# A change to a kernel

A Trainium2 kernel in raw Bass. Each change is traced through the code before it is run; then its result is given, and at the end why.

## The inputs

The reference program's inputs, by name, type and shape:

~~~text
x: float32 [32, 64, 128]
ctx_1024: float32 [32, 64, 128]
L0_xattn_Wq: float32 [128, 128]
L0_xattn_bq: float32 [128]
L0_xattn_Wk: float32 [128, 128]
L0_xattn_bk: float32 [128]
L0_xattn_Wv: float32 [128, 128]
L0_xattn_bv: float32 [128]
L0_xattn_Wo: float32 [128, 128]
L0_xattn_bo: float32 [128]
L0_ffn_w_gate: float32 [128, 8]
L0_ffn_w_g: float32 [8, 128, 176]
L0_ffn_w_u: float32 [8, 128, 176]
L0_ffn_w_d: float32 [8, 176, 128]
L1_xattn_Wq: float32 [128, 128]
L1_xattn_bq: float32 [128]
L1_xattn_Wk: float32 [128, 128]
L1_xattn_bk: float32 [128]
L1_xattn_Wv: float32 [128, 128]
L1_xattn_bv: float32 [128]
L1_xattn_Wo: float32 [128, 128]
L1_xattn_bo: float32 [128]
L1_ffn_gate_w: float32 [128, 8]
L1_ffn_W1: float32 [8, 128, 512]
L1_ffn_b1: float32 [8, 512]
L1_ffn_W2: float32 [8, 512, 128]
L1_ffn_b2: float32 [8, 128]
~~~

## The kernel

This version passes the check below. Parts that the changes do not touch are left out, as marked.

~~~python
from contextlib import ExitStack
import numpy as np
import concourse.bass as bass
from concourse import mybir
F32 = mybir.dt.float32
F16 = mybir.dt.float16
BF16 = mybir.dt.bfloat16
U32 = mybir.dt.uint32
ALU = mybir.AluOpType
ACT = mybir.ActivationFunctionType
AX = mybir.AxisListType
P = 128
# ... lines 13 to 17 left out
PAIRS = HEADS // 2
QUADS = 4
QUAD = HEADS // QUADS
HALF = HEADS * SEQ // 2
VW = HD + 1
EXPERTS = 8
M0 = 176
M1 = 512
HID0 = EXPERTS * M0
STEPS0 = HID0 // P
STEPS1 = M1 // P
G = 4
EPS = 1e-5
WSCALE = 1024.0
ASCALE = 16.0
HI_ROW, LO_ROW, HI2_ROW = 0, 32, 64
def positive_wait(eng, sem, value):
    if not isinstance(value, int) or value > 0:
        eng.wait_ge(sem, value)
def build(nc, a, out):
    tokens = a["x"].shape[0] * a["x"].shape[1]
    TILES = tokens // P
    GROUPS = TILES // G
    GT = G * P
    with ExitStack() as ctx:
# ... lines 43 to 47 left out
        mv = sb("mean_var", [P, TILES, 2], F32)
# ... lines 49 to 64 left out
        cols = sb("cols", [P, P], F32)
        N_B1 = EXPERTS * STEPS1
        bias16 = sb("bias16", [P, 6], F32)
        bv_cols = sb("bv_cols", [P, 2, 2, 64], F16)
# ... lines 69 to 74 left out
        identb = sb("identb", [P, P], BF16)
        minus_ones = sb("minus_ones", [P, HALF], BF16)
# ... lines 77 to 94 left out
        w_stage0 = [w12_flat[:, :].bitcast(F32)[:, n * HID0:(n + 1) * HID0] for n in range(3)]
# ... lines 96 to 109 left out
        pT = carve([2, 2, PAIRS, P], F16)
        p_f = carve([2, 4 * P], F32)
        mx = carve([2, HEADS], F32)
        m_cols = carve([2, P], BF16)
        m_T = carve([2, P], BF16)
# ... lines 115 to 117 left out
        ones_raw = p_f[:, 0, 0:HALF // 2].bitcast(F16)
# ... lines 119 to 138 left out
        comb16 = carve([TILES, P], F16)
        ps = ctx.enter_context(nc.psum_tensor("ps", [P, 8, 512], F32))
        half_bank = [ps[:, b, :].bitcast(F16) for b in range(8)]
# ... lines 142 to 148 stand in the diff
        A = sems("s_half s_ps mx mh ml mt_ps mt fold ex p_ps p_hi p_f p_lo p_lop o_ps rd on ot_ps ot_hi ot_lo y_ps res", "_a")
        F = [sems("xh xt_ps xt_hi xt_lo lg_ps lg top idx ex pr oh cb c16 ct_ps ct_a ct_d "
                  "up act hi lo down res " + ("t1 gt", "b1 b2_ps b2_r")[l], f"_f{l}") for l in range(2)]
        w_in = [a["L0_ffn_w_g"].rearrange("e d m -> d e m"), a["L0_ffn_w_u"].rearrange("e d m -> d e m"),
                a["L0_ffn_w_d"].rearrange("e m d -> (e m) d").rearrange("(j p) d -> p j d", p=P)]
        w_out = [wg, wu, wd]
# ... lines 155 to 160 stand in the diff
        W_NAMES = [f"L{l}_xattn_W{n}" for l in range(2) for n in "qkvo"]
        def alive(t):
            return not isinstance(t, int) or 0 <= t < TILES
        def value_parts(j, h2):
            rows = slice(64 * h2, 64 * h2 + 64)
# ... lines 166 to 170 left out
        def _(sp):
# ... lines 172 to 202 left out
            sp.wait_ge(s["zero"], 4)
            sp.wait_ge(s["ones"], 6)
            place_keys(0, 0)
            for c in range(3):
                sp.dma_start(w_stage0[c].rearrange("p (a b) -> p a b", b=w_in[c].shape[2]), w_in[c]).then_inc(s["ch0_in"], 16)
            sp.dma_start(iota8[:, :], a["iota8"]).then_inc(s["cst"], 16)
            sp.dma_start(expert_rows[:, :], a["expert_rows"]).then_inc(s["cst"], 16)
            def load_chunk(c):
                sp.dma_start(w_stage[:, c % 2, :].rearrange("p (a b) -> p a b", b=chunks[c].shape[2]),
                             chunks[c]).then_inc((s["ch_in0"], s["ch_in1"])[c % 2], 16)
            load_chunk(0)
# ... lines 214 to 220 stand in the diff
            for g in range(GROUPS):
                sp.wait_ge(F[1]["res"], (EXPERTS - 1) * GROUPS + g + 1)
                sp.dma_start(out_dram[:, G * g:G * (g + 1), :], x[:, G * g:G * (g + 1), :]).then_inc(s["out_d"], 16)
            sp.wait_ge(s["out_d"], 16 * GROUPS)
        @block.scalar
        def _(act):
            act.wait_ge(s["ones"], 1)
# ... lines 228 to 230 left out
            def weights_high(l):
                act.wait_ge(s["wt_ps"], l + 1)
                nc.scalar.activation(wq32[:, l, :], ps[:, 6 + l, 0:P], ACT.Copy, scale=ASCALE).then_inc(s["wt_hi"], 1)
                nc.scalar.activation(wT[:, 0, 4 * l + 1:4 * l + 4, :], ps[:, 6 + l, P:4 * P].rearrange("p (a b) -> p a b", a=3),
                                     ACT.Copy, scale=ASCALE).then_inc(s["wt_hi"], 1)
            def keys_high(l, g):
                n = GROUPS * l + g
                act.wait_ge(KV["k_ps"], n + 1)
                nc.scalar.activation(k_T[:, 0, g * GT:(g + 1) * GT], ps[:, 2 + g % 2, :], ACT.Identity,
                                     bias=bias16[:, 3 * l + 1:3 * l + 2]).then_inc(KV["k_hi"], 1)
            def values_high(l, j):
                act.wait_ge(KV["v_ps"], 2 * GROUPS * l + j + 1)
# ... lines 243 to 259 stand in the diff
                    T = TILES * l + t
                    if alive(t + 1):
                        act.wait_ge(q["p_ps"], 2 * T + 3)
# ... lines 263 to 290 stand in the diff
                    step(t)
            def routing_high(q, g):
                act.wait_ge(q["xt_ps"], g + 1)
                nc.scalar.activation(xTa[:, 0, g * GT:(g + 1) * GT], ps[:, xta_bank[g], :], ACT.Copy).then_inc(q["xt_hi"], 1)
            def routing(l):
                q = F[l]
# ... lines 297 to 303 left out
            def experts0():
                q = F[0]
                with act.Fori(0, GROUPS // 2) as i:
                    for k in range(2 * STEPS0 + 1):
                        n = 2 * STEPS0 * i + k
                        if k < 2 * STEPS0:
# ... lines 310 to 312 left out
                            nc.scalar.activation(act_f[:, k % 4, :], ps[:, k % 2, :], ACT.Silu,
                                                 scale=1 / WSCALE).then_inc(q["act"], 1)
# ... lines 315 to 325 left out
            def experts1():
                q = F[1]
                K = GROUPS * STEPS1
                def expert(e):
                    nc.scalar.activation(b1_now[:, :], b1_col[:, e, :], ACT.Copy).then_inc(q["b1"], 1)
                    act.wait_ge(q["b1"], e + 1)
                    for k in range(K):
# ... lines 333 to 335 left out
                        nc.scalar.activation(act_f[:, k % 4, :], ps[:, k % 4, :], ACT.Gelu,
                                             bias=b1_now[:, k % STEPS1:k % STEPS1 + 1], scale=1 / WSCALE).then_inc(q["act"], 1)
                        act.wait_ge(q["act"], n + 1)
                        positive_wait(act, q["down"], n - 3)
                        nc.scalar.activation(hid[:, k % 4, 0, :], act_f[:, k % 4, :], ACT.Copy).then_inc(q["hi"], 1)
# ... lines 341 to 343 left out
            weights_high(0)
            act.wait_ge(s["col_ps"], 1)
            nc.scalar.activation(cols[:, :], ps[:, 5, 0:P], ACT.Copy)
# ... lines 347 to 369 stand in the diff
        @block.gpsimd
        def _(pool):
            nc.gpsimd.memset(minus_half[:, :], -0.5).then_inc(s["zero"], 1)
            nc.gpsimd.memset(vals_flat[:, :].bitcast(F32), 0.0).then_inc(s["zero"], 1)
            nc.gpsimd.memset(bv_cols[:, :, :, :].rearrange("p l i c -> p (l i c)").bitcast(F32), 0.0).then_inc(s["zero"], 1)
            nc.gpsimd.memset(keys[:, 1, :, :].rearrange("p j k -> p (j k)").bitcast(F32), 0.0).then_inc(s["zero"], 1)
            nc.gpsimd.memset(comb16.rearrange("p t c -> p (t c)").bitcast(F32), 0.0).then_inc(s["zero"], 1)
            def rstds(t, width, n, slot=0):
                pool.wait_ge(s["agg"], n + width)
                nc.gpsimd.tensor_tensor(mv[:, bass.ds(t, width), :], mv_now[:, slot:slot + width, :],
                                        zero_eps[:, :].unsqueeze(1).broadcast_to([P, width, 2]), ALU.add).then_inc(s["ag"], width)
                pool.wait_ge(s["ag"], n + width)
                nc.gpsimd.tensor_tensor(rstd[:, bass.ds(t, width)], mv[:, bass.ds(t, width), 1:2].rearrange("p a o -> p (a o)"),
                                        minus_half[:, 0:1].broadcast_to([P, width]), ALU.pow).then_inc(s["rs"], width)
            def queries_normalise(l, g):
                positive_wait(pool, KV["xt_ps"], GROUPS * l + g - 1)
                pool.wait_ge(s["rs"], 2 * l * TILES + G * (g + 1))
                for t in range(G * g, G * g + G):
                    nc.gpsimd.tensor_scalar(fx[:, g % 2, (t % G) * P:(t % G + 1) * P], x[:, t, :], mv[:, t, 0:1], rstd[:, t:t + 1],
                                            ALU.subtract, ALU.mult).then_inc(KV["xh"], 1)
            def attention(l):
                q = A
                def step(t):
                    T = TILES * l + t
                    if alive(t + 1):
                        pool.wait_ge(q["p_f"], T + 2)
                        pool.wait_ge(q["p_hi"], 2 * T + 4)
# ... lines 397 to 405 stand in the diff
            for g in range(GROUPS):
                rstds(G * g, G, G * g)
                queries_normalise(0, g)
            attention(0)
            pool.wait_ge(s["rs"], 2 * TILES)
            q = F[0]
# ... lines 412 to 425 left out
        def _(dve):
            def carry_wait():
                nc.vector.tensor_copy(wait_carrier[:, 1:2], wait_carrier[:, 0:1])
            def spread(t, slot):
                nc.vector.bn_stats(stats[:, slot, :], x[:, t, :]).then_inc(s["st"], 1)
            def mean_var(slot):
                nc.vector.bn_aggr(mv_now[:, slot, :], stats[:, slot, :]).then_inc(s["agg"], 1)
# ... lines 433 to 442 left out
            def weights_low(l):
                dve.wait_ge(s["wt_hi"], 2 * l + 2)
                nc.vector.scalar_tensor_tensor(wT[:, 1, 4 * l + 1:4 * l + 4, :].rearrange("p a b -> p (a b)"), ps[:, 6 + l, P:4 * P], ASCALE,
                                               wT[:, 0, 4 * l + 1:4 * l + 4, :].rearrange("p a b -> p (a b)"),
                                               ALU.mult, ALU.subtract).then_inc(s["wt_lo"], 1)
            def value_bias_columns():
                for l in range(2):
                    nc.vector.tensor_copy(bv_cols[:, l, 0, 0:64:32], bias16[:, 3 * l + 2:3 * l + 3].broadcast_to([P, 2])).then_inc(s["bv"], 1)
                dve.wait_ge(s["bv"], 2)
                for l in range(2):
                    nc.vector.tensor_tensor(bv_cols[:, l, 1, 0:64:32], bias16[:, 3 * l + 2:3 * l + 3].broadcast_to([P, 2]), bv_cols[:, l, 0, 0:64:32],
                                            ALU.subtract).then_inc(s["bv"], 1)
            def output_bias():
# ... lines 456 to 462 stand in the diff
                dve.wait_ge(s["bo"], 4)
                nc.vector.tensor_tensor(bias_rows[32:33, :, :], bias_sum[32:33, :, :], bias_hi[32:33, :, :], ALU.subtract).then_inc(s["bo"], 1)
            def group_statistics(g):
                dve.wait_ge((s["ld_x0"], s["ld_x1"], s["ld_x2"], s["ld_x3"])[g], 16)
                positive_wait(dve, s["agg"], G * g)
                for t in range(G):
                    spread(G * g + t, t)
                dve.wait_ge(s["st"], G * g + G)
                positive_wait(dve, s["ag"], G * g)
                for t in range(G):
                    mean_var(t)
            weights_low(0)
            dve.wait_ge(s["zero"], 2)
            for h2 in range(2):
                r = slice(64 * h2, 64 * h2 + 64)
                nc.vector.memset(vals[r, 0, :, :, :, h2, HD:VW].rearrange("p t b a o -> p (t b a) o"), 1.0).then_inc(s["ones"], 1)
# ... lines 479 to 485 stand in the diff
                nc.vector.tensor_scalar(b2_hi[r, :], b2_raw[r, :], WSCALE, None, ALU.mult).then_inc(s["small_hi"], 1)
                for l in range(2):
                    nc.vector.tensor_scalar(gate_w[:, l, 0, :], gate_raw[:, l, :], WSCALE, None, ALU.mult).then_inc(s["small_hi"], 1)
                dve.wait_ge(s["small_hi"], 5)
                nc.vector.scalar_tensor_tensor(b2_rows[r, :], b2_raw[r, :], WSCALE, b2_hi[r, :], ALU.mult, ALU.subtract).then_inc(s["small_lo"], 1)
                for l in range(2):
                    nc.vector.scalar_tensor_tensor(gate_w[:, l, 1, :], gate_raw[:, l, :], WSCALE, gate_w[:, l, 0, :],
                                                   ALU.mult, ALU.subtract).then_inc(s["small_lo"], 1)
            def keys_low(l, g):
                dve.wait_ge(KV["k_hi"], GROUPS * l + g + 1)
                r = slice(g * GT, (g + 1) * GT)
                nc.vector.scalar_tensor_tensor(k_T[:, 1, r], ps[:, 2 + g % 2, :], bias16[:, 3 * l + 1:3 * l + 2], k_T[:, 0, r],
                                               ALU.add, ALU.subtract).then_inc(KV["k_lo"], 1)
            def values_low(l, j):
                for h2 in range(2):
                    dve.wait_ge(KV["v_hi"], 4 * GROUPS * l + 2 * j + h2 + 1)
                    hi, lo, f = value_parts(j, h2)
                    nc.vector.tensor_tensor(lo, f, hi, ALU.subtract).then_inc(KV["v_lo"], 1)
            def queries_low(l, g):
                dve.wait_ge(KV["q_hi"], GROUPS * l + g + 1)
                r = slice(g * GT, (g + 1) * GT)
                nc.vector.scalar_tensor_tensor(q_T[:, 1, r], ps[:, 7, :], bias16[:, 3 * l:3 * l + 1], q_T[:, 0, r],
                                               ALU.add, ALU.subtract).then_inc(KV["q_lo"], 1)
            def attention(l):
# ... lines 510 to 515 stand in the diff
                    if alive(t - 1):
                        dve.wait_ge(q["o_ps"], T)
                        o = ps[:, 6, 0:PAIRS * PER_TILE * 2 * VW].rearrange("p (a b h v) -> p a b h v", b=2, h=2, v=VW)
                        nc.vector.reciprocal(rden[:, u, :].rearrange("p (a h) -> p a h", h=2), o[:, :, 0, :, HD]).then_inc(q["rd"], 1)
                        dve.wait_ge(q["rd"], T)
                        positive_wait(dve, q["ot_ps"], T - 2)
                        for b in range(PER_TILE):
                            rows = slice(64 * b, 64 * b + 64)
                            nc.vector.tensor_tensor(
                                o_n[rows, u, :].rearrange("p (a h v) -> p a h v", h=2, v=HD), o[rows, :, b, :, 0:HD],
                                rden[rows, u, :].rearrange("p (a h o) -> p a h o", h=2, o=1).broadcast_to([64, PAIRS, 2, HD]),
                                ALU.mult).then_inc(q["on"], 1)
                    if alive(t + 1):
                        dve.wait_ge(q["p_hi"], 2 * T + 3)
# ... lines 530 to 535 stand in the diff
                        nc.vector.tensor_tensor(oT[:, u, 1, :], ps[:, 7, 0:P], oT[:, u, 0, :], ALU.subtract).then_inc(q["ot_lo"], 1)
                    if alive(t + 3):
                        v = (t + 3) % 2
# ... lines 539 to 543 left out
                        positive_wait(dve, q["mt_ps"], T + 2)
                        m4 = mx[:, v, :].rearrange("p (n j) -> p n j", n=QUADS)
                        m_hi, m_lo = (m_cols[:, v, :].rearrange("p (n c j) -> p n c j", n=QUADS, j=QUAD)[:, :, c, :] for c in range(2))
                        nc.vector.tensor_copy(m_hi, m4).then_inc(q["mh"], 1)
                    if alive(t - 1):
                        dve.wait_ge(q["y_ps"], T)
                        nc.vector.scalar_tensor_tensor(x[:, t - 1, :], ps[:, 7, P:2 * P], inv, x[:, t - 1, :], ALU.mult, ALU.add).then_inc(q["res"], 1)
# ... lines 551 to 565 stand in the diff
                        low(F[l], LOW.index(t))
                    if t in NORMALISE:
# ... lines 568 to 576 stand in the diff
                normalise(l, GROUPS - 1)
                rank(q, GROUPS - 2)
                low(q, GROUPS - 1)
# ... lines 580 to 635 left out
            def experts0():
                q = F[0]
                nc.vector.memset(wait_carrier[:, :], 0.0).then_inc(q["res"], 1)
                with dve.Fori(0, GROUPS // 2) as i:
                    for k in range(2 * STEPS0):
                        n = 2 * STEPS0 * i + k
                        dve.wait_ge(q["act"], n + 1)
                        nc.vector.scalar_tensor_tensor(act_f[:, k % 4, :], ps[:, 2 + k % 2, :], 1 / WSCALE, act_f[:, k % 4, :],
                                                       ALU.mult, ALU.mult).then_inc(q["t1"], 1)
                        dve.wait_ge(q["t1"], n + 1)
                        if k >= 4:
                            dve.wait_ge(q["lo"], n - 3)
                        nc.vector.tensor_tensor(gated[:, k % 4, :], ps[:, 4 + k % 2, :], act_f[:, k % 4, :], ALU.mult).then_inc(q["gt"], 1)
# ... lines 649 to 655 stand in the diff
                        if k == STEPS0 + 4:
                            residual0(i, 0)
                    residual0(i, 1)
            def residual0(i, half):
                q = F[0]
                gi = 2 * i + half
                dve.wait_ge(q["down"], 2 * STEPS0 * i + STEPS0 * (half + 1))
                nc.vector.scalar_tensor_tensor(
                    x[:, bass.ds(8 * i + 4 * half, G), :].rearrange("p t d -> p (t d)"), ps[:, 6 + half, :], 1 / WSCALE,
                    x[:, bass.ds(8 * i + 4 * half, G), :].rearrange("p t d -> p (t d)"), ALU.mult, ALU.add).then_inc(q["res"], 1)
# ... lines 666 to 706 left out
            def accumulate(e, g, done):
                q = F[1]
                dve.wait_ge(q["down"], STEPS1 * done)
                for t in range(G):
# ... lines 711 to 732 stand in the diff
            for g in range(GROUPS):
# ... lines 734 to 740 stand in the diff
        @block.tensor
        def _(pe):
            def three(dst, lhs, rhs, start=True, stop=True, **kw):
                pe.matmul(dst, lhs[0], rhs[0], start=start, stop=False, **kw)
                pe.matmul(dst, lhs[0], rhs[1], start=False, stop=False, **kw)
                return pe.matmul(dst, lhs[1], rhs[0], start=False, stop=stop, **kw)
            pe.wait_ge(s["ids"], 16)
            def transpose_weights(l):
                pe.wait_ge((s["ld_w0"], s["ld_w1"])[l], 16 * 4)
                for n in range(4):
                    mm = pe.transpose(ps[:, 6 + l, n * P:(n + 1) * P], w_raw[:, 4 * l + n, :], ident[:, :])
                mm.then_inc(s["wt_ps"], 1)
            def W(l, which):
                n = 4 * l + "qkvo".index(which)
                return wT[:, 0, n, :], wT[:, 1, n, :]
            def transpose_context(g):
                pe.wait_ge((s["ld_c0"], s["ld_c1"], s["ld_c2"], s["ld_c3"])[g], 16)
                positive_wait(pe, s["ct_lo"], g - 1)
                for n in range(G):
                    mm = pe.transpose(ps[:, g % 2, n * P:(n + 1) * P], ctx_raw[:, G * g + n, :], ident[:, :])
                mm.then_inc(s["ct_ps"], 1)
            def project_keys(l, g):
# ... lines 763 to 765 left out
                r = slice(g * GT, (g + 1) * GT)
                three(ps[:, 2 + g % 2, :], W(l, "k"), (ctx_T[:, 0, r], ctx_T[:, 1, r])).then_inc(KV["k_ps"], 1)
            def project_values(l, j):
                wv = W(l, "v")
                positive_wait(pe, KV["v_lo"], 4 * GROUPS * l + 2 * j - 2)
                if l == 0 and j == 1:
                    pe.wait_ge(s["cols"], 1)
                for n in range(4):
                    c = [ctx_T[:, i, (4 * j + n) * SEQ:(4 * j + n + 1) * SEQ] for i in range(2)]
                    for ci, wi in ((0, 0), (0, 1), (1, 0)):
                        for h2 in range(2):
# ... lines 777 to 789 stand in the diff
            def output_bias():
# ... lines 791 to 803 stand in the diff
                    if alive(t + 1):
                        for h in range(2):
                            pe.wait_ge(q["ex"], 2 * T + 3 + h)
                            positive_wait(pe, (q["p_lo"], q["p_f"])[h], T + 1)
                            for n in range(4):
# ... lines 809 to 814 stand in the diff
                            pe.wait_ge(KV["kd0"], 16 * QUADS * QUAD * (l + 1))
                        else:
                            pe.wait_ge(KV["kd1"], 16 * QUADS * QUAD * (l + 1))
                        positive_wait(pe, q["ex"], 2 * T + 4)
                        scores(t + 3, v, 0).then_inc(q["s_half"], 1)
                    if alive(t - 1):
                        pe.wait_ge(q["on"], 2 * T)
                        pe.wait_ge(q["mt"], min(T + 3, TILES * (l + 1)))
                        positive_wait(pe, q["res"], T - 1)
                        pe.transpose(ps[:, 7, 0:P], o_n[:, (t - 1) % 2, :], ident[:, :]).then_inc(q["ot_ps"], 1)
                    if alive(t + 2):
                        v = t % 2
                        pe.wait_ge(q["mt"], T + 3)
                        for h in range(2):
                            r = slice(64 * h, 64 * h + 64)
                            pe.matmul(ps[:, 2 * v + h, :], m_T[r, v, :], minus_ones[r, :], start=False, stop=True,
                                      skip_group_check=True).then_inc(q["fold"], 1)
                    if alive(t + 3):
                        pe.wait_ge(q["s_half"], T + 4)
                        scores(t + 3, (t + 3) % 2, 1).then_inc(q["s_ps"], 1)
                    if alive(t - 1):
                        pe.wait_ge(q["ot_lo"], T)
                        dst = ps[:, 7, P:2 * P]
                        three(dst, (oT[:, (t - 1) % 2, 0, :], oT[:, (t - 1) % 2, 1, :]), W(l, "o"), stop=False)
                        pe.matmul(dst, two_rows[:, :], bias_rows[:, l, :], start=False, stop=True).then_inc(q["y_ps"], 1)
                    if alive(t):
                        pe.wait_ge(q["p_hi"], 2 * T + 2)
# ... lines 842 to 857 stand in the diff
                        group_logits(l, LOGITS.index(t))
                def scores(t, v, odd):
                    for first, i in ((0, 0), (0, 1), (2, 0), (0, 2), (2, 1), (2, 2)):
                        n = first + odd
                        rows = slice(32 * n, 32 * n + 32)
                        qi, ki = ((0, 0), (0, 1), (1, 0))[i]
                        for b in range(PER_TILE):
                            tok = slice(P * t + SEQ * b, P * t + SEQ * b + SEQ)
                            mm = pe.matmul(ps[64 * b:64 * b + 64, 2 * v + n // 2, HALF // 2 * odd:HALF // 2 * (odd + 1)].rearrange("p (j k) -> p j k", j=QUAD),
# ... lines 867 to 870 left out
            def transpose_group(l, g):
# ... lines 872 to 876 left out
                for k in range(G):
                    pe.wait_ge(q["xh"], G * g + k + 1)
                    mm = pe.transpose(ps[:, xta_bank[g], k * P:(k + 1) * P], fx[:, g % 2, k * P:(k + 1) * P], ident[:, :])
                mm.then_inc(q["xt_ps"], 1)
            def group_logits(l, g):
# ... lines 882 to 890 left out
                for t in range(G * g, G * g + G):
                    r = slice(t * P, (t + 1) * P)
                    mm = three(ps[:, logit_bank[g % 2], t * EXPERTS:(t + 1) * EXPERTS], (xTa[:, 0, r], xTa[:, 1, r]),
                               (gate_w[:, l, 0, :], gate_w[:, l, 1, :]))
                mm.then_inc(q["lg_ps"], 1)
            def routing(l):
# ... lines 897 to 902 left out
                for t in range(TILES):
                    c = (t % 8) * P
                    mm = pe.transpose(half_bank[6 + t // 8][:, c:c + P], comb16[:, t, :], ident16[:, :])
                    if t % 8 == 7:
                        mm.then_inc(q["ct_ps"], 1)
            def down(dst, h, w, first, last):
                for t in range(G):
                    r = slice(t * P, (t + 1) * P)
                    mm = three(dst[:, r], (h[:, 0, r], h[:, 1, r]), w, start=first and t == 0, stop=last, skip_group_check=True)
# ... lines 912 to 918 stand in the diff
                    for k in range(K + LAG):
                        if k < K:
                            n = K * i + k
                            f = slice((k % STEPS0) * P, (k % STEPS0 + 1) * P)
# ... lines 923 to 926 left out
                            three(ps[:, k % 2, :], (wg[:, 0, f], wg[:, 1, f]), xs)
                            three(ps[:, 2 + k % 2, :], (wu[:, 0, f], wu[:, 1, f]), xs)
# ... lines 929 to 942 left out
            def up(e, k, n):
                q = F[1]
                g, f = divmod(k, STEPS1)
                fs = slice(f * P, (f + 1) * P)
                r = slice(g * GT, (g + 1) * GT)
                positive_wait(pe, q["act"], n - 3)
# ... lines 949 to 955 stand in the diff
                q = F[1]
                def output_biases(g):
                    if g >= 2:
                        pe.wait_ge(q["b2_r"], g - 1)
                    for t in range(G):
                        r = slice((G * g + t) * P, (G * g + t + 1) * P)
                        mm = pe.matmul(ps[:, 6 + g % 2, t * P:(t + 1) * P], combT[:, r], b2_rows[:, :], start=True, stop=True)
                    mm.then_inc(q["b2_ps"], 1)
                def expert(e, ahead):
                    for k in range(K1):
# ... lines 966 to 973 left out
                        if f == 0:
                            positive_wait(pe, q["res"], GROUPS * e + (g - 1))
# ... lines 976 to 979 left out
                with pe.Fori(1, EXPERTS - 1) as e:
                    expert(e, True)
                expert(EXPERTS - 1, False)
# ... lines 983 to 1008 stand in the diff
def constants():
    rows = np.zeros((P, HID0), np.float16)
    for r in (HI_ROW, LO_ROW):
        rows[r + np.arange(HID0) // M0, np.arange(HID0)] = 1
# ... lines 1013 to 1016 left out
    return {"minus_ones": minus, "ident": np.eye(P, dtype=np.float32), "expert_rows": rows, "two_rows": two,
# ... lines 1018 to 1031 left out
~~~

## The check

Each version is built for the chip and then run in the instruction-level simulator with its race detector on. The run must end, and the outputs must be finite and agree with the reference within bounds. A version can fail by a data race, a semaphore race, a deadlock, NaN or inf, wrong values, a read of memory that it has not written, or a refusal by the build. The simulator fills memory that was never written with NaN and refuses most reads of bytes that still belong to an earlier tile.

## Change 1, to the kernel above

~~~diff
--- before.py
+++ after.py
@@ -142,7 +142,7 @@
         m_bank = ps[:, 7, 2 * P:2 * P + P // 2].bitcast(BF16)
         xta_bank = (0, 1, 0, 1)
         logit_bank = (3, 4)
-        NORMALISE, TRANSPOSE, HIGH, LOW, LOGITS, RANK = (11, 12, 14), (13, 14, 15), (13, 14, 15), (13, 14, 15), (14, 15, 16), (15, 16)
+        NORMALISE, TRANSPOSE, HIGH, LOW, LOGITS, RANK = (11, 12, 15), (13, 14, 16), (13, 14, 16), (13, 14, 16), (14, 15, 16), (15, 16)
         s = sems("ld_x0 ld_x1 ld_x2 ld_x3 ld_c0 ld_c1 ld_c2 ld_c3 ld_w0 ld_w1 ld_k ld_s col_ps cols ids ones wt_ps wt_hi wt_lo ct_ps ct_hi ct_lo "
                  "small_hi small_lo zero st agg ag rs out_d ch0_in ch_in0 ch_in1 ch_hi ch_lo cst bv bo_ps bo")
         KV = sems("k_ps k_hi k_lo v_ps v_hi v_lo kd0 kd1 xh xt_ps xt q_ps q_hi q_lo", "_kv")
@@ -155,6 +155,8 @@
         chunks = [a["L1_ffn_W1"][e:e + 2].rearrange("e d f -> d e f") for e in range(0, EXPERTS, 2)]
         chunks += [a["L1_ffn_W2"][e:e + 2].rearrange("e (j p) d -> p (e j) d", p=P) for e in range(0, EXPERTS, 2)]
         CHUNK_STEPS = (2, 7, 12, 17)
+        PIECE_STEPS = (1, 3, 5, 7, 9, 11)
+        PIECES = len(PIECE_STEPS)
         x_dram = a["x"].rearrange("b s d -> (b s) d").rearrange("(t p) d -> p t d", p=P)
         c_dram = a["ctx_1024"].rearrange("b s d -> (b s) d").rearrange("(t p) d -> p t d", p=P)
         out_dram = out.rearrange("b s d -> (b s) d").rearrange("(t p) d -> p t d", p=P)
@@ -214,7 +216,7 @@
             load_chunk(1)
             place_keys(0, 1)
             for c in range(2, len(chunks)):
-                sp.wait_ge(s["ch_lo"], 3 + 2 * (c - 1))
+                sp.wait_ge(s["ch_lo"], PIECES + 2 * (c - 1))
                 load_chunk(c)
             place_keys(1, 0)
             place_keys(1, 1)
@@ -243,17 +245,20 @@
                 for h2 in range(2):
                     hi, lo, f = value_parts(j, h2)
                     nc.scalar.activation(hi, f, ACT.Copy).then_inc(KV["v_hi"], 1)
-            def queries_high(l, g):
+            def turned_queries(l, g):
                 n = GROUPS * l + g
                 act.wait_ge(KV["xt_ps"], n + 1)
                 positive_wait(act, KV["q_ps"], n - 1)
                 nc.scalar.activation(xT32[:, g % 2, :], ps[:, 6, :], ACT.Copy).then_inc(KV["xt"], 1)
+            def queries_high(l, g):
+                n = GROUPS * l + g
                 act.wait_ge(KV["q_ps"], n + 1)
                 nc.scalar.activation(q_T[:, 0, g * GT:(g + 1) * GT], ps[:, 7, :], ACT.Identity,
                                      bias=bias16[:, 3 * l:3 * l + 1]).then_inc(KV["q_hi"], 1)
-            def split_high(c):
+            def split_high(n):
+                c, r = n // 2, slice(n % 2 * HID0 // 2, (n % 2 + 1) * HID0 // 2)
                 act.wait_ge(s["ch0_in"], 16 * 3)
-                nc.scalar.activation(w_out[c][:, 0, :], w_stage0[c], ACT.Copy, scale=WSCALE).then_inc(s["ch_hi"], 1)
+                nc.scalar.activation(w_out[c][:, 0, r], w_stage0[c][:, r], ACT.Copy, scale=WSCALE).then_inc(s["ch_hi"], 1)
             def attention(l):
                 q = A
                 def step(t):
@@ -263,28 +268,29 @@
                         positive_wait(act, q["o_ps"], T)
                         nc.scalar.activation(pT[:, (t + 1) % 2, 0, 0:4, :], ps[:, 4, :].rearrange("p (a b) -> p a b", a=4),
                                              ACT.Copy).then_inc(q["p_hi"], 1)
+                    if alive(t + 1):
+                        act.wait_ge(q["p_ps"], 2 * T + 4)
+                        nc.scalar.activation(pT[:, (t + 1) % 2, 0, 4:8, :], ps[:, 5, :].rearrange("p (a b) -> p a b", a=4),
+                                             ACT.Copy).then_inc(q["p_hi"], 1)
+                    if alive(t + 2):
+                        act.wait_ge(q["mt_ps"], T + 3)
+                        positive_wait(act, q["fold"], 2 * T + 2)
+                        nc.scalar.activation(m_T[:, t % 2, :], m_bank, ACT.Copy).then_inc(q["mt"], 1)
                     if alive(t - 1):
                         act.wait_ge(q["ot_ps"], T)
                         positive_wait(act, q["y_ps"], T - 2)
                         nc.scalar.activation(oT[:, (t - 1) % 2, 0, :], ps[:, 7, 0:P], ACT.Copy).then_inc(q["ot_hi"], 1)
-                    if alive(t + 1):
-                        act.wait_ge(q["p_ps"], 2 * T + 4)
-                        nc.scalar.activation(pT[:, (t + 1) % 2, 0, 4:8, :], ps[:, 5, :].rearrange("p (a b) -> p a b", a=4),
-                                             ACT.Copy).then_inc(q["p_hi"], 1)
-                        positive_wait(act, q["p_lop"], T)
-                        nc.scalar.activation(p_f[:, (t + 1) % 2, :], ps[:, 5, :], ACT.Copy).then_inc(q["p_f"], 1)
                     if alive(t + 2):
                         for h in range(2):
                             act.wait_ge(q["fold"], 2 * T + 5 + h)
                             positive_wait(act, q["p_ps"], 2 * T + 1 + h)
                             nc.scalar.activation(probs[:, t % 2, h * HALF:(h + 1) * HALF], ps[:, 2 * (t % 2) + h, :], ACT.Exp,
                                                  scale=float(HD) ** -0.5 / ASCALE ** 2).then_inc(q["ex"], 1)
-                    if alive(t + 3):
-                        act.wait_ge(q["mt_ps"], T + 4)
-                        positive_wait(act, q["fold"], 2 * T + 4)
-                        nc.scalar.activation(m_T[:, (t + 3) % 2, :], m_bank, ACT.Copy).then_inc(q["mt"], 1)
-                    if l == 0 and t in (3, 7, 11):
-                        split_high((3, 7, 11).index(t))
+                    if alive(t + 1):
+                        positive_wait(act, q["p_lop"], T)
+                        nc.scalar.activation(p_f[:, (t + 1) % 2, :], ps[:, 5, :], ACT.Copy).then_inc(q["p_f"], 1)
+                    if l == 0 and t in PIECE_STEPS:
+                        split_high(PIECE_STEPS.index(t))
                     if t in HIGH:
                         routing_high(F[l], HIGH.index(t))
                 for t in range(-3, TILES + 1):
@@ -347,23 +353,34 @@
             nc.scalar.activation(bias16[:, :], ps[:, 5, N_B1:N_B1 + 6], ACT.Copy, scale=ASCALE).then_inc(s["cols"], 1)
             act.wait_ge(s["cols"], 1)
             act.wait_ge(s["zero"], 3)
-            for g in range(GROUPS):
+            def context_high(g):
                 act.wait_ge(s["ct_ps"], g + 1)
                 nc.scalar.activation(ctx_T[:, 0, g * GT:(g + 1) * GT], ps[:, g % 2, :], ACT.Copy).then_inc(s["ct_hi"], 1)
+            context_high(0)
+            context_high(1)
+            for g in range(GROUPS):
                 keys_high(0, g)
                 values_high(0, 2 * g)
                 values_high(0, 2 * g + 1)
+                turned_queries(0, g)
+                if g + 2 < GROUPS:
+                    context_high(g + 2)
+                if g == 1:
+                    weights_high(1)
                 queries_high(0, g)
-            weights_high(1)
             attention(0)
             routing(0)
             experts0()
-            act.wait_ge(F[0]["res"], GROUPS + 1)
             for g in range(GROUPS):
                 keys_high(1, g)
                 values_high(1, 2 * g)
                 values_high(1, 2 * g + 1)
-                queries_high(1, g)
+                if g == 0:
+                    act.wait_ge(F[0]["res"], GROUPS + 1)
+                turned_queries(1, g)
+                if g > 0:
+                    queries_high(1, g - 1)
+            queries_high(1, GROUPS - 1)
             attention(1)
             routing(1)
             experts1()
@@ -397,9 +414,9 @@
                         positive_wait(pool, q["o_ps"], T)
                         nc.gpsimd.tensor_tensor(pT[:, (t + 1) % 2, 1, 4:8, :].rearrange("p a b -> p (a b)"), p_f[:, (t + 1) % 2, :],
                                                 pT[:, (t + 1) % 2, 0, 4:8, :].rearrange("p a b -> p (a b)"), ALU.subtract).then_inc(q["p_lop"], 1)
-                    if alive(t - 1):
-                        rstds(t - 1, 1, t + ((2 * l + 1) * TILES - 1), (t - 1) % 2)
-                for t in range(-3, TILES + 1):
+                    if alive(t - 2):
+                        rstds(t - 2, 1, t + ((2 * l + 1) * TILES - 2), t % 2)
+                for t in range(-3, TILES + 2):
                     step(t)
             pool.wait_ge(s["zero"], 4)
             pool.wait_ge(s["ones"], 2)
@@ -456,7 +473,7 @@
                 dve.wait_ge(s["bo_ps"], 1)
                 for r in (0, 32):
                     nc.vector.scalar_tensor_tensor(bias_sum[r:r + 1, :, :], bias_raw[r:r + 1, :, :], ASCALE ** 2,
-                                                   ps[r:r + 1, 0, 0:2 * P].rearrange("p (l d) -> p l d", l=2), ALU.mult, ALU.add).then_inc(s["bo"], 1)
+                                                   ps[r:r + 1, 6, 0:2 * P].rearrange("p (l d) -> p l d", l=2), ALU.mult, ALU.add).then_inc(s["bo"], 1)
                 dve.wait_ge(s["bo"], 2)
                 nc.vector.tensor_copy(bias_rows[0:1, :, :], bias_sum[0:1, :, :]).then_inc(s["bo"], 1)
                 nc.vector.tensor_copy(bias_hi[32:33, :, :], bias_sum[32:33, :, :]).then_inc(s["bo"], 1)
@@ -479,7 +496,6 @@
             nc.vector.tensor_copy(ident16[:, :], ident[:, :])
             nc.vector.tensor_copy(identb[:, :], ident[:, :]).then_inc(s["ones"], 1)
             def small_operands():
-                dve.wait_ge(s["ld_s"], 16 * (1 + 4 + 2 + 3 + 1))
                 for r in (HI_ROW, LO_ROW):
                     nc.vector.tensor_scalar(b2_rows[r:r + EXPERTS, :], b2_raw[r:r + EXPERTS, :], WSCALE, None, ALU.mult).then_inc(s["small_hi"], 1)
                 r = slice(HI2_ROW, HI2_ROW + EXPERTS)
@@ -510,6 +526,13 @@
                 q = A
                 inv = 1 / ASCALE ** 2
                 hh = HEADS // 2
+                def statistics(t):
+                    dve.wait_ge(q["res"], TILES * l + t + 1)
+                    positive_wait(dve, s["agg"], t + ((2 * l + 1) * TILES - 1))
+                    spread(t, t % 2)
+                    dve.wait_ge(s["st"], t + (2 * l + 1) * TILES + 1)
+                    positive_wait(dve, s["ag"], t + ((2 * l + 1) * TILES - 1))
+                    mean_var(t % 2)
                 def step(t):
                     T = TILES * l + t
                     u = (t - 1) % 2
@@ -530,6 +553,8 @@
                         positive_wait(dve, q["o_ps"], T)
                         nc.vector.tensor_tensor(pT[:, (t + 1) % 2, 1, 0:4, :].rearrange("p a b -> p (a b)"), ps[:, 4, :],
                                                 pT[:, (t + 1) % 2, 0, 0:4, :].rearrange("p a b -> p (a b)"), ALU.subtract).then_inc(q["p_lo"], 1)
+                    if alive(t - 2):
+                        statistics(t - 2)
                     if alive(t - 1):
                         dve.wait_ge(q["ot_hi"], T)
                         positive_wait(dve, q["y_ps"], T - 2)
@@ -551,15 +576,12 @@
                     if alive(t + 3):
                         dve.wait_ge(q["mh"], T + 4)
                         nc.vector.tensor_tensor(m_lo, m4, m_hi, ALU.subtract).then_inc(q["ml"], 1)
-                    if alive(t - 1):
-                        dve.wait_ge(q["res"], T)
-                        positive_wait(dve, s["agg"], t + ((2 * l + 1) * TILES - 2))
-                        spread(t - 1, u)
-                        dve.wait_ge(s["st"], t + (2 * l + 1) * TILES)
-                        positive_wait(dve, s["ag"], t + ((2 * l + 1) * TILES - 2))
-                        mean_var(u)
-                    if l == 0 and t in (3, 7, 11):
-                        chunk0_low((3, 7, 11).index(t))
+                    if l == 0 and t in PIECE_STEPS:
+                        chunk0_low(PIECE_STEPS.index(t))
+                    if l == 0 and t == -2:
+                        output_bias()
+                    if l == 0 and t == 0:
+                        small_operands()
                     if t in RANK:
                         rank(F[l], RANK.index(t))
                     if t in LOW:
@@ -568,9 +590,11 @@
                         normalise(l, NORMALISE.index(t))
                 for t in range(-3, TILES + 1):
                     step(t)
-            def chunk0_low(c):
-                dve.wait_ge(s["ch_hi"], c + 1)
-                nc.vector.scalar_tensor_tensor(w_out[c][:, 1, :], w_stage0[c], WSCALE, w_out[c][:, 0, :],
+                statistics(TILES - 1)
+            def chunk0_low(n):
+                c, r = n // 2, slice(n % 2 * HID0 // 2, (n % 2 + 1) * HID0 // 2)
+                dve.wait_ge(s["ch_hi"], n + 1)
+                nc.vector.scalar_tensor_tensor(w_out[c][:, 1, r], w_stage0[c][:, r], WSCALE, w_out[c][:, 0, r],
                                                ALU.mult, ALU.subtract).then_inc(s["ch_lo"], 1)
             def routing(l):
                 q = F[l]
@@ -649,7 +673,7 @@
                         for h in range(2):
                             if k - h in CHUNK_STEPS:
                                 m = CHUNK_STEPS.index(k - h)
-                                dve.wait_ge(s["ch_hi"], 4 * i + (3 + m + 1))
+                                dve.wait_ge(s["ch_hi"], 4 * i + (PIECES + m + 1))
                                 r = slice(h * M1, (h + 1) * M1)
                                 nc.vector.scalar_tensor_tensor(w12[:, 1, 4 * i + m, r], w_stage[:, m % 2, r], WSCALE,
                                                                w12[:, 0, 4 * i + m, r], ALU.mult, ALU.subtract).then_inc(s["ch_lo"], 1)
@@ -711,22 +735,29 @@
                     ins = nc.vector.scalar_tensor_tensor(x[:, G * g + t, :], ps[:, 4 + g % 2, t * P:(t + 1) * P],
                                                          comb[:, G * g + t, bass.ds(e, 1)], x[:, G * g + t, :], ALU.mult, ALU.add)
                 ins.then_inc(q["res"], 1)
-            for g in range(GROUPS):
-                group_statistics(g)
+            def context_low(g):
                 dve.wait_ge(s["ct_hi"], g + 1)
                 r = slice(g * GT, (g + 1) * GT)
                 nc.vector.tensor_tensor(ctx_T[:, 1, r], ps[:, g % 2, :], ctx_T[:, 0, r], ALU.subtract).then_inc(s["ct_lo"], 1)
-                if g == 0:
-                    dve.wait_ge(s["cols"], 1)
-                    value_bias_columns()
+            context_low(0)
+            group_statistics(0)
+            context_low(1)
+            dve.wait_ge(s["cols"], 1)
+            for g in range(GROUPS):
                 keys_low(0, g)
                 values_low(0, 2 * g)
                 values_low(0, 2 * g + 1)
+                if g + 1 < GROUPS:
+                    group_statistics(g + 1)
+                if g + 2 < GROUPS:
+                    context_low(g + 2)
+                if g == 0:
+                    value_bias_columns()
+                if g == 1:
+                    weights_low(1)
+                    dve.wait_ge(s["ld_s"], 16 * (1 + 4 + 2 + 3 + 1))
+                    nc.vector.tensor_copy(minus_ones[:, :], ones_raw).then_inc(s["ones"], 1)
                 queries_low(0, g)
-            weights_low(1)
-            small_operands()
-            nc.vector.tensor_copy(minus_ones[:, :], ones_raw).then_inc(s["ones"], 1)
-            output_bias()
             attention(0)
             routing(0)
             experts0()
@@ -734,7 +765,9 @@
                 keys_low(1, g)
                 values_low(1, 2 * g)
                 values_low(1, 2 * g + 1)
-                queries_low(1, g)
+                if g > 0:
+                    queries_low(1, g - 1)
+            queries_low(1, GROUPS - 1)
             attention(1)
             routing(1)
             experts1()
@@ -777,13 +810,15 @@
                             mm = pe.matmul(ps[64 * h2:64 * h2 + 64, 4 + j % 2, n * P:(n + 1) * P], c[ci], wv[wi],
                                            start=(ci + wi == 0), stop=(ci == 1))
                 mm.then_inc(KV["v_ps"], 1)
-            def project_queries(l, g):
+            def turn_queries(l, g):
                 n = GROUPS * l + g
                 pe.wait_ge(KV["xh"], TILES * l + G * g + G)
                 positive_wait(pe, KV["xt"], n)
                 for k in range(G):
                     mm = pe.transpose(ps[:, 6, k * P:(k + 1) * P], fx[:, g % 2, k * P:(k + 1) * P], ident[:, :])
                 mm.then_inc(KV["xt_ps"], 1)
+            def project_queries(l, g):
+                n = GROUPS * l + g
                 pe.wait_ge(KV["xt"], n + 1)
                 positive_wait(pe, KV["q_lo"], n)
                 pe.matmul(ps[:, 7, :], wq32[:, l, :], xT32[:, g % 2, :], start=True, stop=True).then_inc(KV["q_ps"], 1)
@@ -791,13 +826,12 @@
                 pe.wait_ge(s["wt_lo"], 2)
                 pe.wait_ge(s["bv"], 4)
                 for l in range(2):
-                    mm = three(ps[0:64, 0, l * P:(l + 1) * P], (bv_cols[:, l, 0, :], bv_cols[:, l, 1, :]), W(l, "o"))
+                    mm = three(ps[0:64, 6, l * P:(l + 1) * P], (bv_cols[:, l, 0, :], bv_cols[:, l, 1, :]), W(l, "o"))
                 mm.then_inc(s["bo_ps"], 1)
             def attention(l):
                 q = A
                 if l == 0:
                     pe.wait_ge(s["ones"], 10)
-                    pe.wait_ge(s["bo"], 5)
                 pe.wait_ge(KV["q_lo"], GROUPS * (l + 1))
                 def step(t):
                     T = TILES * l + t
@@ -809,6 +843,11 @@
                                 c = (4 * h + n) * P
                                 mm = pe.transpose(ps[:, 4 + h, n * P:(n + 1) * P], probs[:, (t + 1) % 2, c:c + P], ident[:, :])
                             mm.then_inc(q["p_ps"], 1)
+                    if alive(t + 2):
+                        pe.wait_ge(q["ml"], T + 3)
+                        positive_wait(pe, q["mt"], T + 2)
+                        positive_wait(pe, q["res"], min(T - 1, TILES * (l + 1)))
+                        pe.transpose(m_bank, m_cols[:, t % 2, :], identb[:, :]).then_inc(q["mt_ps"], 1)
                     if alive(t + 3):
                         v = (t + 3) % 2
                         if t + 3 < G:
@@ -842,16 +881,13 @@
                         pe.wait_ge(q["p_lo"], T + 1)
                         pe.wait_ge(q["p_lop"], T + 1)
                         positive_wait(pe, q["on"], 2 * T)
+                        if l == 0 and t == 0:
+                            pe.wait_ge(s["bo"], 5)
                         for n in range(PAIRS):
                             w = PER_TILE * 2 * VW
                             mm = three(ps[:, 6, n * w:(n + 1) * w].rearrange("p (b v) -> p b v", b=PER_TILE), (pT[:, t % 2, 0, n, :], pT[:, t % 2, 1, n, :]),
                                        [vals[:, i, t, :, n, :, :].rearrange("p b h v -> p b (h v)") for i in range(2)])
                         mm.then_inc(q["o_ps"], 1)
-                    if alive(t + 3):
-                        pe.wait_ge(q["ml"], T + 4)
-                        positive_wait(pe, q["mt"], T + 3)
-                        positive_wait(pe, q["res"], T)
-                        pe.transpose(m_bank, m_cols[:, (t + 3) % 2, :], identb[:, :]).then_inc(q["mt_ps"], 1)
                     if t in TRANSPOSE:
                         transpose_group(l, TRANSPOSE.index(t))
                     if t in LOGITS:
@@ -912,7 +948,7 @@
                 return mm
             def experts0():
                 q = F[0]
-                pe.wait_ge(s["ch_lo"], 3)
+                pe.wait_ge(s["ch_lo"], PIECES)
                 K = 2 * STEPS0
                 LAG = 3
                 with pe.Fori(0, GROUPS // 2) as i:
@@ -949,7 +985,7 @@
                 three(ps[:, k % 4, :], (w1[:, 0, e, fs], w1[:, 1, e, fs]),
                       (xTa[:, 0, r], xTa[:, 1, r])).then_inc(q["up"], 1)
             def expert1_start():
-                pe.wait_ge(s["ch_lo"], 3 + 2 * len(chunks))
+                pe.wait_ge(s["ch_lo"], PIECES + 2 * len(chunks))
                 for k in range(LAG1):
                     up(0, k, k)
             def experts1():
@@ -983,26 +1019,34 @@
             transpose_weights(0)
             pe.wait_ge(s["ld_k"], 16 * 7)
             pe.transpose(ps[:, 5, 0:P], col_raw[:, :], ident[:, :]).then_inc(s["col_ps"], 1)
+            transpose_context(0)
+            transpose_context(1)
             for g in range(GROUPS):
-                transpose_context(g)
                 project_keys(0, g)
                 project_values(0, 2 * g)
                 project_values(0, 2 * g + 1)
-                if g == 0:
-                    pe.wait_ge(s["wt_lo"], 1)
+                turn_queries(0, g)
+                if g + 2 < GROUPS:
+                    transpose_context(g + 2)
+                if g == 1:
+                    pe.wait_ge(KV["q_lo"], g)
+                    transpose_weights(1)
+                    pe.wait_ge(s["wt_lo"], 2)
                 project_queries(0, g)
-            pe.wait_ge(KV["q_lo"], GROUPS)
-            transpose_weights(1)
             output_bias()
             attention(0)
             routing(0)
             experts0()
-            pe.wait_ge(F[0]["res"], GROUPS + 1)
             for g in range(GROUPS):
                 project_keys(1, g)
                 project_values(1, 2 * g)
                 project_values(1, 2 * g + 1)
-                project_queries(1, g)
+                if g == 0:
+                    pe.wait_ge(F[0]["res"], GROUPS + 1)
+                turn_queries(1, g)
+                if g > 0:
+                    project_queries(1, g - 1)
+            project_queries(1, GROUPS - 1)
             attention(1)
             routing(1)
             experts1()
~~~

### Trace

1. Hunks in order.
- NORMALISE, TRANSPOSE, HIGH and LOW shift group 2 from 14/15 to 15/16. PIECE_STEPS and PIECES=6 are new.
- SP waits on `ch_lo` from base 6.
- ACT: queries_high is split into turned_queries (bank 6) and queries_high (bank 7). split_high works in halves. Attention steps are reordered (p_hi pair, m_T, oT, exp, p_f). Contexts 0 and 1 run ahead, weights_high(1) sits at g=1, and the layer 1 `res` wait moves later.
- Pool: rstds handles tile t-2, with one more step.
- DVE: output bias reads bank 6. small_operands loses its `ld_s` wait. statistics(t-2) runs mid-step, chunk0_low in halves, output_bias at t=-2, small_operands at t=0. The prologue is reordered and layer 1 queries lag one group.
- PE: turn_queries/project_queries split, output bias into bank 6, m transpose moved one step later and first, `bo` wait moved to t=0, `ch_lo` bases 6, prologue and layer 1 reordered.

2. Chunk 0 halves. `slice(n % 2 * HID0 // 2, (n % 2 + 1) * HID0 // 2)` with HID0=1408 gives 0:704 and 704:1408. n=0..5 gives c=0,0,1,1,2,2. ACT raises `ch_hi` to 6 and DVE raises `ch_lo` to 6. Later chunks give one high and two lows each. SP for c=2 waits 6+2=8, both lows of chunk 0. DVE waits 4i+6+m+1: the first is 7, the last 14. The final PE wait is 6+16=22, the full total. w_stage0 lies in w12_flat; PE waits `ch_lo` 6 before experts0, and ACT's first SiLU in experts0 needs that PE work.

3. Prologue, could it hang? PE: contexts 0 and 1 (the second waits ct_lo 0), keys, values 0 and 1, turn(0) on `xh` 4. That comes from Pool after `agg` 4, and DVE reaches group_statistics(0) after context_low(0). ACT raises `cols` before any context copy. transpose_context(2) needs ct_lo 1, which exists. DVE then runs group_statistics(1), needing `ag` 4 from Pool, and context_low(2), needing ct_hi 3, which ACT issues after turned(0). project_queries(0,0) needs xt 1.
At g=1: turn(1), context 3 on ct_lo 2, `q_lo` 1, transpose_weights(1). ACT reaches weights_high(1) after context_high(3); DVE reaches weights_low(1) after context_low(3). PE passes wt_lo 2 and projects. No cycle, provided the unseen `ld_s` loads are not gated on later work.

4. Bank 7 at g=1: query 0 was read by ACT (q_hi) and DVE (q_lo 1) before the weights land. `pe.wait_ge(s["wt_lo"], 2)` covers their readers before query 1. Bank 6 at g=0 held layer 0 weights, and the wt_lo 1 wait is gone. turn_queries waits `xh` 4, which follows Pool, which follows DVE statistics issued behind weights_low(0) and its `wt_hi` 2 wait. The Trainium skill's PSUM page calls the VectorE queue strict FIFO, so the bn_aggr increments come after the reader; Vector instructions also drain. That route replaces the dropped wait. project_keys' own waits are left out.

5. Output bias in bank 6. The last turned read is covered by xt 4 in project_queries(0,3). DVE reads rows 0 and 32 at t=-2 and raises `bo` to 5. The next bank 6 write is the o product at t=0, behind `pe.wait_ge(s["bo"], 5)`; bias_rows is first read at t=1. Since bo_ps is raised before PE enters attention, DVE cannot stall there. Where bias_raw, b2_raw and gate_raw live is left out; an overlap with attention buffers cannot be judged. ones_raw lies in p_f slot 0: minus_ones copies it at g=1, and ACT's first p_f write needs PE work behind `ones` 10.

6. Attention, middle step t=5, l=0, T=5. PE transposes m on ml 8 (DVE step 4), mt 7 (ACT step 4), res 4 (DVE step 4). Bank 7 then has no pending reader: res 4 means tile 3's y and oT reads are over. ACT copies m_T on mt_ps 8 and fold 12; folds after step 3 total 12, and step 3 used the same slot 1. The PE ot transpose waits mt min(8,16)=8, so ACT is out of bank 7. ACT's oT copy follows. Folds wait mt 8, exp waits fold 15 and 16, p_f waits p_lop 5. DVE's m_cols write waits mt_ps 7, the last reader of that slot. No loop of waits appears.
First trip t=-2, T=-2: ml 1, mt 0, mt_ps 1. Layer 1, T=14: ml 17, mt 16, res 13. Last, t=14: no m transpose; min(33-16,16)=16 is met.

7. Does the m transpose disturb accumulation? The PSUM page says a 2-byte transpose clears bank bits. y in bank 7 is four consecutive PE matmuls later in the step, so nothing open is lost. Scores and folds are in banks 0 to 3.

8. p_f later: bank 5 is rewritten at step t+1 only after p_f T+2, its last reader. p_hi for half 1 precedes it on ACT. Pool waits both p_f and p_hi.

9. Statistics: at step t DVE handles tile t-2, res T-1, set in the previous step. For tile t' the agg wait is t'+15, freeing slot t'%2 from t'-2; ag likewise, satisfied by Pool step t-2. Pool uses n=t+14 and slot t%2, the same slot. Last: DVE statistics(15) after the loop makes agg 32; Pool t=17 waits 32, rs reaches 32. Matches.

10. Routing: normalise(2) at DVE step 15 needs tile 11, whose rstd is produced at Pool step 13. PE transposes group 2 at step 16. DVE step 16 ranks group 1 (logits from PE step 15), then runs low(2) after ACT's high. group_logits(2) follows on PE. Order holds. Bank 0 at step 13 held tile 14 scores; PE has already waited its exp in that step.

11. Layer 1 start without the early res wait. PE writes banks 2 to 5. DVE reads banks 2 to 5 in t1 and gt, before the low part that the final down products need; lines 929-942 are left out, but down consumes h[1]. Only residual0 stays open, on banks 6/7, and turn_queries waits res 5 before bank 6. Lag: turn(1,1) needs xt 5, from turned(1,0). turned(1,2) needs q_ps 5, from project_queries(1,0) one iteration earlier, freeing xT32 slot 0. values(1,2) needs v_lo 18, met by values_low(1,0). DVE lags identically. No cycle; whether k_T shares bytes with expert buffers is unseen, yet their users end with the last down.

12. No printed place fails. The riskiest new accesses are the layer 0 turn into bank 6 without the dropped `wt_lo` wait, closed by `pe.wait_ge(KV["xh"], TILES * l + G * g + G)` through Pool and DVE, and the bias read in bank 6, closed by `pe.wait_ge(s["bo"], 5)`. The remaining doubt is a raw operand sharing attention memory, which could appear as a race or as wrong values. The forecast is a pass.

Verdict before the run: it passes the check (chance of passing: 73 in 100).

### Result

The version passed the check. It also gave the right result on a Trainium2 chip.

## Why change 1 passed

A near version failed with a data race:

~~~text
PsumBankConflict: PSUM bank conflict (core 0): PE WRITE(ps) and the earlier DVE READ(ps) both use PSUM bank 0, partitions 0-31, and nothing orders them: the earlier instruction is DVE instruction #94 and engine PE is only synchronized with DVE instructions through #93.
Prior Instruction I-2039 : DVE TensorScalarPtr wait:S[bo_ps]>=1 out=[dt.float32@bias_sum_set:[[256, 1], [1, 256]]] in=[dt.float32@bias_raw_set:[[256, 1], [1, 256]], 256, dt.float32@ps_set:[[4096, 1], [1, 256]]] op0=AluOpType.mult reverse0=False op1=AluOpType.add reverse1=False apply_transpose=False is_tensor_scalar_addr=False is_scalar_tensor_tensor=True is_tensor_tensor_scan=False negate_second_output=False  update:S[bo]++1
[cut]
~~~

From that version to this one:

~~~diff
--- before.py
+++ after.py
@@ -474,5 +474,5 @@
                 for r in (0, 32):
                     nc.vector.scalar_tensor_tensor(bias_sum[r:r + 1, :, :], bias_raw[r:r + 1, :, :], ASCALE ** 2,
-                                                   ps[r:r + 1, 0, 0:2 * P].rearrange("p (l d) -> p l d", l=2), ALU.mult, ALU.add).then_inc(s["bo"], 1)
+                                                   ps[r:r + 1, 6, 0:2 * P].rearrange("p (l d) -> p l d", l=2), ALU.mult, ALU.add).then_inc(s["bo"], 1)
                 dve.wait_ge(s["bo"], 2)
                 nc.vector.tensor_copy(bias_rows[0:1, :, :], bias_sum[0:1, :, :]).then_inc(s["bo"], 1)
@@ -579,5 +579,5 @@
                     if l == 0 and t in PIECE_STEPS:
                         chunk0_low(PIECE_STEPS.index(t))
-                    if l == 0 and t == -1:
+                    if l == 0 and t == -2:
                         output_bias()
                     if l == 0 and t == 0:
@@ -827,5 +827,5 @@
                 pe.wait_ge(s["bv"], 4)
                 for l in range(2):
-                    mm = three(ps[0:64, 0, l * P:(l + 1) * P], (bv_cols[:, l, 0, :], bv_cols[:, l, 1, :]), W(l, "o"))
+                    mm = three(ps[0:64, 6, l * P:(l + 1) * P], (bv_cols[:, l, 0, :], bv_cols[:, l, 1, :]), W(l, "o"))
                 mm.then_inc(s["bo_ps"], 1)
             def attention(l):
@@ -874,5 +874,4 @@
                     if alive(t - 1):
                         pe.wait_ge(q["ot_lo"], T)
-                        pe.wait_ge(s["bo"], 5)
                         dst = ps[:, 7, P:2 * P]
                         three(dst, (oT[:, (t - 1) % 2, 0, :], oT[:, (t - 1) % 2, 1, :]), W(l, "o"), stop=False)
@@ -883,4 +882,6 @@
                         pe.wait_ge(q["p_lop"], T + 1)
                         positive_wait(pe, q["on"], 2 * T)
+                        if l == 0 and t == 0:
+                            pe.wait_ge(s["bo"], 5)
                         for n in range(PAIRS):
                             w = PER_TILE * 2 * VW
@@ -1032,7 +1033,6 @@
                     transpose_weights(1)
                     pe.wait_ge(s["wt_lo"], 2)
-                if g == 3:
-                    output_bias()
                 project_queries(0, g)
+            output_bias()
             attention(0)
             routing(0)
~~~

The bias product is the weak place. `output_bias()` on PE now writes `ps[0:64, 6, ...]`, and DVE reads it only inside attention, at `t == -2`, while PE runs ahead. Bank 6 is free before it, because `project_queries(0, 3)` waits `xt` 4. The next writer of bank 6 is the o product at t=0, behind `pe.wait_ge(s["bo"], 5)`. `bo` reaches 5 only after both PSUM reads and the three operations that follow them.

The near version kept the product in bank 0, read it at `t == -1`, and waited for `bo` only before the y product. Scores and folds of even tiles write bank 0 with no `bo` wait. The message names a PE write against DVE #94, the bias read, with PE synchronized only through #93. The PE instruction is not printed. It is likely the fold of tile 2 at t=0, since PE has then waited `ml` 3, the DVE increment likely just before `output_bias()`.

The rule comes from the message and the PSUM page: two engines may not touch one bank and quadrant unordered. In the starting kernel `pe.wait_ge(s["bo"], 5)` stood at the head of layer 0 attention, before any score.

The trace in hindsight. The forecast was right. Step 5 decided it: it finds the next bank 6 writer, the o product at t=0, and the `bo` 5 wait in front of it. Step 12 names that line again. Recounted: `ch_lo` 8 and 22, `xt` 4, `ml` 8, `mt` 7, `res` 4, `fold` 12, 15 and 16, and `agg` 32 all agree. One phrase in step 1 is loose: the m transpose moved one step later, but it is not first in the PE step, since the `probs` transposes under `alive(t + 1)` stand before it.

Steps 3, 4, 5, 10 and 11 rest partly on left-out lines: the `ld_s` loads, the waits in `project_keys`, where `bias_raw` and the other raw operands live, the normalise and routing bodies, and possible shared bytes with `k_T`. The pass settles these for this version in the simulator. The chip gave the right result too.

To carry over. When a change delays the reader of a PSUM product or moves its wait later, list every PE write to that bank after the product, and check that what PE has waited for before the first of them covers the reader, by the reader's own semaphore or a later one.
